# A change to a kernel

A Trainium2 kernel in raw Bass. Each change is traced through the code before it is run; then its result is given, and at the end why.

## The inputs

From the reference program:

~~~python
kernel_name = 'mk_decoder_postln_d2_seqx_r4_184c0b'
~~~

The reference program's inputs, by name, type and shape:

~~~text
x: float32 [1, 2048, 256]
ctx_768: float32 [1, 1601, 192]
L0_attn_conv_w: float32 [256, 1, 3, 3]
L0_attn_pe_w: float32 [256, 256]
L0_attn_qkv_w: float32 [768, 256]
L0_attn_out_w: float32 [256, 256]
L0_xattn_w_q: float32 [256, 1024]
L0_xattn_w_k: float32 [192, 1024]
L0_xattn_w_v: float32 [192, 1024]
L0_xattn_w_out: float32 [1024, 256]
L0_xattn_b_out: float32 [256]
L0_ffn_norm_weight: float32 [256]
L0_ffn_router_weight: float32 [16, 256]
L0_ffn_router_bias: float32 [16]
L0_ffn_fc1_weight: float32 [16, 1024, 256]
L0_ffn_fc1_bias: float32 [16, 1024]
L0_ffn_fc2_weight: float32 [16, 256, 1024]
L0_ffn_fc2_bias: float32 [16, 256]
L1_attn_wq: float32 [256, 2, 128]
L1_attn_wk: float32 [256, 2, 128]
L1_attn_wv: float32 [256, 2, 128]
L1_attn_wo: float32 [2, 128, 256]
L1_xattn_w_q: float32 [256, 256]
L1_xattn_b_q: float32 [256]
L1_xattn_w_k: float32 [192, 256]
L1_xattn_b_k: float32 [256]
L1_xattn_w_v: float32 [192, 256]
L1_xattn_b_v: float32 [256]
L1_xattn_w_o: float32 [256, 256]
L1_xattn_b_o: float32 [256]
L1_ffn_routing_token: float32 [256]
L1_ffn_gamma_light: float32 [256]
L1_ffn_w1_light: float32 [256, 128]
L1_ffn_b1_light: float32 [128]
L1_ffn_w2_light: float32 [128, 256]
L1_ffn_b2_light: float32 [256]
L1_ffn_gamma_heavy: float32 [256]
L1_ffn_w1_heavy: float32 [256, 1024]
L1_ffn_b1_heavy: float32 [1024]
L1_ffn_w2_heavy: float32 [1024, 256]
L1_ffn_b2_heavy: float32 [256]
~~~

## The kernel

This version passes the check below. Parts that the changes do not touch are left out, as marked.

~~~python
import concourse.bass as bass
import numpy as np
from concourse import mybir
from contextlib import ExitStack
F32 = mybir.dt.float32
BF16 = mybir.dt.bfloat16
F32R = mybir.dt.float32r
U32 = mybir.dt.uint32
ALU = mybir.AluOpType
ACT = mybir.ActivationFunctionType
AX = mybir.AxisListType
P = 128
T = 2048
D = 256
NT = T // P
DJ = D // P
CTX = 1601
DC = 192
CJ = 96
NC_ = (CTX + P - 1) // P
LAST = CTX - (NC_ - 1) * P
QG = 512
LN_EPS = 1e-5
BIG = 1e30
class Seq:
    def __init__(self, eng, sem):
        self.eng, self.sem, self.n = eng, sem, 0
    def __call__(self, ins):
        self.n += 1
        ins.then_inc(self.sem, 1)
        self.eng.wait_ge(self.sem, self.n)
# ... lines 32 to 37 left out
        def _(sp):
            for s in sems:
                sp.sem_inc(s, FIRST)
class Mem:
    def __init__(self, nc, ctx, sems):
        self.nc, self.ctx, self.sems = nc, ctx, sems
    def sb(self, name, shape, dt=F32):
        return self.ctx.enter_context(self.nc.sbuf_tensor(name, shape, dt))
    def ps(self, name, shape, dt=F32):
        return self.ctx.enter_context(self.nc.psum_tensor(name, shape, dt))
    def sem(self, name):
        self.sems.append(self.nc.alloc_semaphore(name=name))
        return self.sems[-1]
def l0_attention_heads(nc, A, G, sems):
    H, HD = 16, 16
    with ExitStack() as ctx:
# ... lines 54 to 83 left out
            def wait_emptied(eng, unit):
                x, n, j = unit
                if x == "v":
                    eng.wait_ge(s_vd if n % 2 else s_va, n // 2 + 1)
                else:
                    eng.wait_ge({"xs": s_xs, "q": s_q, "k": s_k}[x], 2 * n + j + 1)
# ... lines 90 to 104 left out
                def _(sp):
                    x_in = A["xT"].rearrange("(j p) t -> p j t", p=P)
                    sp.dma_start(xp[:, :, 1:515], x_in[:, :, 0:514]).then_inc(s_in, 16)
                    sp.dma_start(cw[:, :, :], A["conv"].rearrange("(j p) k -> p j k", p=P)).then_inc(s_cw, 16)
                    sp.dma_start(xp[:, :, 515:T + 1], x_in[:, :, 514:T]).then_inc(s_in2, 16)
                    sp.dma_start(pe[:, :, :], A["peT"].rearrange("(j p) n -> p j n", p=P)).then_inc(s_w, 16)
                    sp.dma_start(wqkv[:, :, :], A["qkvT"].rearrange("(j p) n -> p j n", p=P)).then_inc(s_w, 16)
                    sp.wait_ge(s_zero, 24)
                    sp.wait_ge(s_q, 2)
                    rows_of(sp, "q", range(16), first, s_first)
                    sp.wait_ge(s_k, 2)
                    rows_of(sp, "k", range(16), first, s_first)
                    sp.wait_ge(s_q, 8)
                    rows_of(sp, "q", range(16), rest, s_rest)
                    sp.wait_ge(s_k, 8)
                    rows_of(sp, "k", range(16), rest, s_rest)
                @block.gpsimd
                def _(pool):
                    nc.gpsimd.memset(xp[:, :, 0:1], 0.0).then_inc(s_edge, 1)
                    nc.gpsimd.memset(xp[:, :, T + 1:T + 2], 0.0).then_inc(s_edge, 1)
                    nc.gpsimd.memset(v1[:, :, :, HD:HD + 1], 1.0).then_inc(s_one, 1)
                    for c in range(16):
                        nc.gpsimd.memset(qT[:, c, :].bitcast(F32), 0.0).then_inc(s_zero, 1)
                    for c in range(8):
                        nc.gpsimd.memset(kT[:, c, :].bitcast(F32), 0.0).then_inc(s_zero, 1)
                    identities(nc, pool, G, s_set)
# ... lines 131 to 198 left out
                def _(act):
                    for n in range(4):
                        for j in range(DJ):
                            act.wait_ge(s_full, place["q", n, j] + 1)
                            nc.scalar.activation(qp[:, j, n * 512:(n + 1) * 512], bank(("q", n, j))[:, :], ACT.Copy)\
                                .then_inc(s_q, 1)
                    for t in range(0, NT, 2):
                        act.wait_ge(s_full, place["v", t, 0] + 1)
                        nc.scalar.activation(v1[:, t, :, 0:HD],
                                             bank(("v", t, 0))[:, 0:D].rearrange("p (c d) -> p c d", d=HD),
                                             ACT.Copy).then_inc(s_va, 1)
        with ExitStack() as c2:
# ... lines 211 to 233 left out
            with nc.Block() as block:
                @block.sync
                def _(sp):
                    sp.dma_start(G.xN[:, :, :], A["x"].rearrange("(t p) d -> p t d", p=P)).then_inc(G.s_x, 16)
# ... lines 238 to 288 left out
                def _(dve):
# ... lines 290 to 310 left out
                    def step(n, u):
                        first = isinstance(n, int) and n == 0
# ... lines 313 to 330 left out
                def _(pool):
                    def step(n, u):
                        pool.wait_ge(s_mx, n + 1)
                        pool.sem_inc(s_go, 1)
                        for half in range(2):
                            r = rows[u][:, half * 1024:(half + 1) * 1024]
                            nc.gpsimd.tensor_scalar(r, r, -1.0, mb[u][:, 0:1], ALU.mult, ALU.add).then_inc(s_df, 1)
                    run(pool, step)
                @block.scalar
                def _(act):
                    def step(n, u):
                        wait(act, s_o, n - NU + 1, n - NU)
                        for half in range(2):
                            act.wait_ge(s_tp, 2 * n + half + 1)
                            nc.scalar.activation(prT[u][:, half * 8:(half + 1) * 8, :], pP[half][:, :, :], ACT.Exp,
                                                 scale=-1.0 / HD ** 0.5).then_inc(s_ex, 1)
                    run(act, step)
# ... lines 348 to 350 left out
def setup(nc, m, G, sems):
    G.ident = m.sb("ident", [P, P])
    G.ident_b = m.sb("ident_b", [P, P], BF16)
    G.ones = m.sb("ones", [P, P])
    G.ones_b = m.sb("ones_b", [P, P], BF16)
    G.scratch = m.sb("scratch", [P, 1])
def identities(nc, pool, G, s_set):
    nc.gpsimd.memset(G.ident[:, :], 0.0).then_inc(s_set, 1)
# ... lines 359 to 361 left out
    nc.gpsimd.affine_select(out=G.ident[:, :], in_=G.ident[:, :], compare_op=ALU.not_equal, fill=1.0,
                            base=0, pattern=[[-1, P]], channel_multiplier=1).then_inc(s_set, 1)
# ... lines 364 to 417 stand in the diff
        w = m.sb("w_out0", [P, DJ, D])
        wv = m.sb("p0wv", [CJ, 2, 1024])
        oT = m.sb("oT0", [P, DJ, T])
        sd, rstd, eps = m.sb("p0sd", [P, NT]), m.sb("p0rstd", [P, NT]), m.sb("p0eps", [P, 1])
        st, mv = m.sb("p0st", [P, NT, 6]), m.sb("p0mv", [P, NT, 2])
        pX = [m.ps(f"pX{i}", [P, 2 * P], BF16) for i in range(2)]
        pY = [m.ps(f"pY{i}", [P, 2, D]) for i in range(2)]
        pZ = [m.ps(f"pZ{i}", [P, 2, D]) for i in range(2)]
        pV = [m.ps(f"p0pV{i}", [P, 512]) for i in range(2)]
        s_w, s_c, s_eps = m.sem("p0_w"), m.sem("p0_ctx"), m.sem("p0_eps")
        s_t, s_even, s_odd = m.sem("p0_rowsT"), m.sem("p0_evencopied"), m.sem("p0_oddcopied")
        s_v, s_vc, s_y, s_add, s_st, s_mv = (m.sem("p0" + k) for k in ("_v", "_vcopied", "_y", "_added", "_stats", "_meanvar"))
        s_sd, s_rs, s_nm, s_z, s_zc = (m.sem("p0" + k) for k in ("_dev", "_devinv", "_normed", "_xT", "_xTcopied"))
        oT_rc = oT[:, :, :].rearrange("p j (r c) -> p j c r", c=16)
        with nc.Block() as block:
            @block.sync
            def _(sp):
                sp.dma_start(wv[:, :, :], A["x0_wv"].rearrange("(j p) n -> p j n", p=CJ)).then_inc(s_c, 16)
                sp.dma_start(G.ctxT[:, :, :], A["ctxP"].rearrange("(j p) t -> p j t", p=CJ)).then_inc(s_c, 16)
                sp.dma_start(w[:, :, :], A["l0_out_wT"].rearrange("(j p) n -> p j n", p=P)).then_inc(s_w, 16)
# ... lines 438 to 529 left out
            def _(dve):
# ... lines 531 to 541 left out
                def normalised(c):
# ... lines 543 to 546 left out
                    for t in range(4 * c, 4 * c + 4):
                        nc.vector.tensor_scalar(G.xN[:, t, :], G.xN[:, t, :], mv[:, t, 0:1], rstd[:, t:t + 1],
                                                ALU.subtract, ALU.mult).then_inc(s_nm, 1)
                nc.vector.memset(eps[:, :], LN_EPS).then_inc(s_eps, 1)
                for c in range(1, 16, 2):
                    dve.wait_ge(s_t, c + 1)
# ... lines 553 to 563 left out
def l0_cross_heads(nc, A, G, sems):
    H, HD = 16, 64
    KV = CTX + 1
    NK = NC_
    GROUPS = (H // 2) * (T // QG)
    STEPS = GROUPS * NK
# ... lines 570 to 572 left out
    NP = 4
    def done(g, kt):
        if g < 0:
            return MX + AHEAD
        return min(GROUPS * MX, MX * (g + 1) + AHEAD + ((kt + 1) * MX) // NK)
# ... lines 578 to 597 stand in the diff
    for i in range(done(-1, 0)):
        first.append(("max", i))
        if i % 3 == 0 and i // 3 < len(later):
            first.append(later[i // 3])
# ... lines 602 to 608 stand in the diff
    with ExitStack() as ctx:
        m = Mem(nc, ctx, sems)
# ... lines 611 to 623 left out
        acc = [m.sb(f"x0acc{i}", [P, 2, QG]) for i in range(2)]
# ... lines 625 to 627 left out
        dn = m.sb("x0dn", [P, QG])
# ... lines 629 to 635 left out
        s_full, s_free = [m.sem(f"x0_slotfull{i}") for i in "012"], [m.sem(f"x0_slotfree{i}") for i in "012"]
        s_set, s_st, s_ex, s_pv = m.sem("x0_set"), m.sem("x0_scores"), m.sem("x0_exp"), m.sem("x0_values")
        s_hi, s_nm, s_sh, s_pa = m.sem("x0_high"), m.sem("x0_negmax"), m.sem("x0_shift"), m.sem("x0_added")
# ... lines 639 to 648 left out
        def wait_emptied(eng, name):
            eng.wait_ge(s_free[number[name] % 3], number[name] // 3 + 1)
# ... lines 651 to 657 left out
        with nc.Block() as block:
# ... lines 659 to 770 left out
                def unit(name):
                    if number[name] >= 3:
                        pe_.wait_ge(s_free[number[name] % 3], number[name] // 3)
                    {"q": project_q, "k": project_k, "v": project_v, "max": maximum, "shift": shift, "sum": total, "out": out}[name[0]](name)
# ... lines 775 to 822 left out
            def _(dve):
# ... lines 824 to 845 left out
                def shift(name):
# ... lines 847 to 863 left out
                def unit(name):
                    if name[0] in ("q", "k"):
                        low(name)
                    elif name[0] == "max":
                        maximum(name)
                    elif name[0] == "shift":
                        shift(name)
                    elif name[0] == "out":
                        added(name)
# ... lines 873 to 882 left out
                def statistics(t):
                    wait_emptied(dve, ("out", GROUPS - 4 + t // 4, t % 4 // 2))
                    nc.vector.bn_stats(G.st[:, t, :], G.xN[:, t, :]).then_inc(s_stat, 1)
                    dve.wait_ge(s_stat, t + 1)
                    nc.vector.bn_aggr(G.mv[:, t, :], G.st[:, t, :])
                for name in first:
                    unit(name)
                for n in range(STEPS):
# ... lines 891 to 893 left out
                    if g and 5 <= kt < 9:
                        reciprocals(g - 1, kt - 5)
                    elif g and kt == 9:
# ... lines 897 to 906 stand in the diff
                def high(name):
                    wait_filled(act, name)
                    if name[0] == "q":
                        if name[1] >= 3:
                            act.wait_ge(s_st, NK * (name[1] - 2))
                        dst, w = qh[name[1] % 3][:, :], QG
                    else:
                        c0, c1 = key_columns(name[2])
                        if name[1] >= 2:
                            act.wait_ge(s_st, 4 * NK * (name[1] - 1))
                        dst, w = kh[name[1] % 2][:, c0:c1], c1 - c0
                    nc.scalar.activation(dst, bank(name)[:, 0:w], ACT.Copy).then_inc(s_hi, 1)
# ... lines 919 to 924 left out
                def copy_out(g):
# ... lines 926 to 928 left out
                    nc.scalar.activation(oc[:, :], pO[:, :], ACT.Copy).then_inc(s_oc, 1)
                def exponentials(n):
                    r = rows(n % NK)
                    act.wait_ge(s_st, n + 1)
# ... lines 933 to 957 left out
def l1_cross_heads(nc, A, G, sems):
    H, HD, W = 16, 16, 32
# ... lines 960 to 962 left out
    HALVES = H
# ... lines 964 to 971 left out
        before = done(u, kt - 1) if kt else done(u - 1, STEPS - 1)
        return range(before, done(u, kt))
    def units_in(u, kt):
        units = []
# ... lines 976 to 992 left out
    last = [("norm", HALVES - 1), ("turn", 1, 2), ("turn", 1, 3)] + [("out", 1, c, b) for c in (2, 3) for b in range(2)]
    number, count = {}, 0
    first = [(x, 0, r) for x in ("k", "q") for r in range(4)] + [("v", t) for t in range(NC_)]
# ... lines 996 to 1004 left out
    with ExitStack() as ctx:
# ... lines 1006 to 1010 left out
        bias = m.sb("x1bias", [P, 4])
# ... lines 1012 to 1025 left out
        st, mv = m.sb("x1st", [P, NT, 6]), m.sb("x1mv", [P, NT, 2])
        sd, rstd, eps = m.sb("x1sd", [P, NT]), m.sb("x1rstd", [P, NT]), m.sb("x1eps", [P, 1])
# ... lines 1028 to 1031 left out
        s_full, s_free = [m.sem(f"x1_slotfull{i}") for i in "012"], [m.sem(f"x1_slotfree{i}") for i in "012"]
        s_st, s_ex, s_pv, s_oc = m.sem("x1_scores"), m.sem("x1_exp"), m.sem("x1_values"), m.sem("x1_outcopied")
        s_hi, s_nm, s_sh, s_row = m.sem("x1_high"), m.sem("x1_negmax"), m.sem("x1_shift"), m.sem("x1_onerow")
        s_stack = [m.sem(f"x1_stack{i}") for i in "01"]
        s_rc, s_wo, s_bo, s_res, s_eps = (m.sem("x1" + k) for k in ("_recip", "_wo", "_bo", "_biasadded", "_epsset"))
        s_bs, s_mv, s_sd, s_rs, s_nd = (m.sem("x1" + k) for k in ("_stats", "_meanvar", "_dev", "_devinv", "_normed"))
# ... lines 1038 to 1045 left out
        def wait_emptied(eng, name):
            eng.wait_ge(s_free[number[name] % 3], number[name] // 3 + 1)
# ... lines 1048 to 1053 left out
        with nc.Block() as block:
# ... lines 1055 to 1164 left out
                def unit(name):
                    if number[name] >= 3:
                        pe_.wait_ge(s_free[number[name] % 3], number[name] // 3)
                    {"q": project, "k": project, "v": project_v, "max": maximum, "shift": shift, "norm": norm,
                     "turn": turn, "out": out}[name[0]](name)
# ... lines 1170 to 1259 left out
                def unit(name):
                    if name[0] == "max":
                        maximum(name)
                    elif name[0] in ("q", "k"):
                        low(name)
                    elif name[0] == "shift":
                        shift(name)
                    elif name[0] == "norm":
                        norm(name)
                    elif name[0] == "out":
                        added(name)
# ... lines 1271 to 1314 left out
            def _(act):
# ... lines 1316 to 1352 left out
                def deviation(c):
                    g = slice(4 * c, 4 * c + 4)
                    act.wait_ge(s_mv, 4 * c + 4)
                    nc.scalar.activation(sd[:, g], mv[:, g, 1], ACT.Sqrt, bias=eps[:, :]).then_inc(s_sd, 1)
                act.wait_ge(s_eps, 1)
# ... lines 1358 to 1367 left out
                for u in range(HALVES):
                    for kt in range(STEPS):
                        exponentials(u, kt, 0)
                        for name in units_in(u, kt):
                            if name[0] in ("q", "k"):
                                high(name)
                            elif name[0] == "turn":
# ... lines 1375 to 1380 left out
                deviation(1)
                turned_rows(("turn", 1, 2))
# ... lines 1383 to 1389 stand in the diff
    NP = 4
    steps = [(x, u) for x in range(NX) for u in range(2 * (x // H) + 2)]
    start = [steps.index((x, 0)) for x in range(NX)] + [len(steps)]
# ... lines 1393 to 1399 stand in the diff
        return [("sum", x), ("out", x, 0), ("out", x, 1)]
    def units_of(x):
        units = maxima(x + 1) if x + 1 < NX else []
        if x >= 1:
            units = units + outputs(x - 1)
        ahead = project(x + 2) if x + 2 < NX else []
        units = units + ahead[:2]
        if x + 1 < NX:
            units.append(("shift", x + 1))
        units = units + ahead[2:]
        if x % 2 == 1 and x >= 3:
            units = units + [("x", (x - 3) // 2, 0), ("x", (x - 3) // 2, 1)]
        return units
    def units_in(n):
        x, u = steps[n]
        units, count = units_of(x), start[x + 1] - start[x]
        return units[u * len(units) // count:(u + 1) * len(units) // count]
    first = project(0) + maxima(0) + project(1) + [("shift", 0)]
    last = outputs(NX - 1) + [("x", NG - 1, 0), ("x", NG - 1, 1)]
# ... lines 1419 to 1421 left out
    with ExitStack() as ctx:
        m = Mem(nc, ctx, sems)
# ... lines 1424 to 1433 left out
        acc = [m.sb(f"a1acc{i}", [P, QG]) for i in range(2)]
        oc = [m.sb(f"a1oc{i}", [P, QG]) for i in range(2)]
        hm = m.sb("a1hm", [P, 4, NG])
        nm = [m.sb(f"a1nm{i}", [P, 4], BF16) for i in range(2)]
        shift = [m.sb(f"a1shift{i}", [1, QG], BF16) for i in range(2)]
        rs = [m.sb(f"a1rs{i}", [P, 4]) for i in range(2)]
# ... lines 1440 to 1445 stand in the diff
        s_full, s_free = [m.sem(f"a1_full{i}") for i in range(3)], [m.sem(f"a1_free{i}") for i in range(3)]
        s_w, s_wv, s_wo = [m.sem(f"a1_w{h}") for h in range(H)], m.sem("a1_wv"), m.sem("a1_wo")
        s_rot, s_set, s_eps = [m.sem(f"a1_tables{c}") for c in range(NG)], m.sem("a1_masks"), m.sem("a1_epsset")
        s_add, s_hi, s_lo = m.sem("a1_rotated"), m.sem("a1_high"), m.sem("a1_low")
        s_nm, s_st, s_ex, s_pv = (m.sem("a1" + k) for k in ("_negmax", "_scores", "_exp", "_values"))
        s_pa, s_oc, s_res = m.sem("a1_added"), m.sem("a1_outcopied"), m.sem("a1_residual")
        s_bs, s_mv, s_sd, s_rs, s_nd = (m.sem("a1" + k) for k in ("_stats", "_meanvar", "_dev", "_devinv", "_normed"))
# ... lines 1453 to 1456 left out
        def emptied(ins, name):
            ins.then_inc(s_free[number[name] % 3], 1)
        def wait_filled(eng, name):
            eng.wait_ge(s_full[number[name] % 3], number[name] // 3 + 1)
        def wait_emptied(eng, name):
            eng.wait_ge(s_free[number[name] % 3], number[name] // 3 + 1)
        def column(x, kt):
            return max(0, kt - 4 * (x // H)) * P
        def sums_done(n):
            total = 0
            for x, u in steps[:n]:
                total += 1 if u == 0 and x >= H else 2
            return total
        with nc.Block() as block:
            @block.sync
            def _(sp):
                def weights(h):
                    for j in range(DJ):
                        sp.dma_start(w[h][:, j, :, :], A["a1_w"][:, j * P:(j + 1) * P, h * HD:(h + 1) * HD]
                                     .rearrange("f p n -> p f n")).then_inc(s_w[h], 16)
                def tables(c):
# ... lines 1478 to 1490 stand in the diff
                nc.gpsimd.memset(mk[:, :], 0.0).then_inc(s_set, 1)
                pool.wait_ge(s_set, 2)
# ... lines 1493 to 1496 left out
                for n, (x, u) in enumerate(steps):
                    total, both = acc[x % 2], pr[n % NP]
                    done = sums_done(n)
                    pool.wait_ge(s_ex, n + 1)
                    if u == 0:
                        if x >= 2:
                            wait_filled(pool, ("sum", x - 2))
# ... lines 1504 to 1506 left out
                        else:
                            nc.gpsimd.tensor_copy(total[:, :], both[:, 0, :]).then_inc(s_pa, 1)
                    for a in range(2):
# ... lines 1510 to 1513 left out
                        nc.gpsimd.tensor_tensor(total[:, c:], total[:, c:], both[:, a, c:], ALU.add).then_inc(s_pa, 1)
            @block.tensor
            def _(pe_):
                def rotated(name):
                    kind, x = name
# ... lines 1519 to 1530 stand in the diff
                            mm = nc.tensor.matmul(bank(name)[:, i * D:(i + 1) * D], G.xT[:, j, t * P:(t + 1) * P],
                                                  wv[:, j, :], start=(j == 0), stop=(j == DJ - 1))
# ... lines 1533 to 1549 left out
                def shifts(name):
                    x = name[1]
                    pe_.wait_ge(s_nm, x + 1)
# ... lines 1553 to 1556 left out
                def total(name):
# ... lines 1558 to 1570 left out
                                              wo[:, x % H, :], start=True, stop=True)
                    filled(mm, name)
                def transposes(name):
# ... lines 1574 to 1580 stand in the diff
                    filled(mm, name)
                def unit(name):
# ... lines 1583 to 1589 stand in the diff
                    if u == 0:
                        pe_.wait_ge(s_lo, 2 * x + 2)
                        wait_emptied(pe_, ("shift", x))
                    if n >= 2:
                        pe_.wait_ge(s_ex, n - 1)
                    for a in range(2):
                        kt = 2 * u + a
                        c = min(column(x, kt), 2 * P)
                        keys, o = slice(kt * P, (kt + 1) * P), pST[n % 2][:, a, c:]
# ... lines 1599 to 1608 left out
                    mm.then_inc(s_st, 1)
# ... lines 1610 to 1636 left out
            def _(dve):
                def low(kind, x):
# ... lines 1639 to 1642 left out
                    dst = ql[h][g % 2][:, :] if kind == "q" else kl[h][:, here]
# ... lines 1644 to 1665 left out
                def maximum(name):
# ... lines 1667 to 1672 left out
                    if i == 3 and p == g:
                        for back in maxima(x)[-3:]:
                            wait_emptied(dve, back)
                        if x >= 2:
                            wait_filled(dve, ("shift", x - 2))
                        nc.vector.tensor_reduce(nm[x % 2][:, :], hm[:, :, 0:g + 1], AX.X, ALU.min).then_inc(s_nm, 1)
                def shifts(name):
                    x = name[1]
                    wait_filled(dve, name)
                    if x >= 2:
                        dve.wait_ge(s_st, start[x - 1])
                    emptied(nc.vector.tensor_copy(shift[x % 2][:, :], bank(name)[0:1, :]), name)
                def total(name):
                    wait_filled(dve, name)
                    emptied(nc.vector.reciprocal(rs[name[1] % 2][:, :],
                                                 bank(name)[:, 0:8].rearrange("p (i two) -> p i two", two=2)[:, :, 0]),
                            name)
                def out(name):
# ... lines 1691 to 1696 stand in the diff
                        t = 4 * (x // H) + 2 * b + i
                        ins = nc.vector.scalar_tensor_tensor(G.xN[:, t, :], bank(name)[:, i * D:(i + 1) * D],
                                                             rs[x % 2][:, 2 * b + i:2 * b + i + 1], G.xN[:, t, :],
                                                             ALU.mult, ALU.add)
                    emptied(ins, name)
                def statistics(c):
                    for t in range(4 * c, 4 * c + 4):
                        wait_emptied(dve, ("out", H * c + 1, t % 4 // 2))
                        nc.vector.bn_stats(st[:, t, :], G.xN[:, t, :]).then_inc(s_bs, 1)
                        dve.wait_ge(s_bs, t + 1)
                        nc.vector.bn_aggr(mv[:, t, :], st[:, t, :]).then_inc(s_mv, 1)
                def normalised(c):
                    g = slice(4 * c, 4 * c + 4)
                    dve.wait_ge(s_sd, c + 1)
                    nc.vector.reciprocal(rstd[:, g], sd[:, g]).then_inc(s_rs, 1)
                    dve.wait_ge(s_rs, c + 1)
# ... lines 1713 to 1726 stand in the diff
                        elif u == 1:
                            normalised((x - 3) // 2)
                    for name in units_in(n):
                        unit(name)
                for name in last[:3]:
                    unit(name)
                statistics(NG - 1)
                normalised(NG - 1)
            @block.scalar
            def _(act):
                def high(name):
# ... lines 1738 to 1740 left out
                    if kind == "q" and x >= 4:
                        act.wait_ge(s_st, start[x - 3])
                    dst = qh[h][g % 2][:, :] if kind == "q" else kh[h][:, g * QG:(g + 1) * QG]
                    nc.scalar.activation(dst, ta["qk".index(kind)][:, :], ACT.Copy).then_inc(s_hi, 1)
                def value_rows(name):
                    t = 2 * name[1]
                    wait_filled(act, name)
                    emptied(nc.scalar.activation(v_all[:, t:t + 2, :], bank(name)[:, :]
                                                 .rearrange("p (t d) -> p t d", t=2), ACT.Copy), name)
                def transposed(name):
# ... lines 1751 to 1753 left out
                    emptied(nc.scalar.activation(G.xT[:, :, t * P:(t + 2) * P], bank(name)[:, :]
                                                 .rearrange("p (j n) -> p j n", j=DJ), ACT.Copy), name)
                def unit(name):
                    if name[0] in ("qs", "ks"):
# ... lines 1758 to 1765 stand in the diff
                    nc.scalar.activation(sd[:, g], mv[:, g, 1], ACT.Sqrt, bias=eps[:, :]).then_inc(s_sd, 1)
                def copy_out(x):
# ... lines 1768 to 1770 left out
                    nc.scalar.activation(oc[x % 2][:, :], pO[:, :], ACT.Copy).then_inc(s_oc, 1)
                def exponentials(n):
                    x, u = steps[n]
                    g = x // H
                    act.wait_ge(s_st, n + 1)
# ... lines 1776 to 1782 left out
                    for a in range(2):
                        c = column(x, 2 * u + a)
# ... lines 1785 to 1796 stand in the diff
                        unit(name)
                copy_out(NX - 1)
                deviation(NG - 1)
                for name in last[3:]:
                    unit(name)
def l0_moe(nc, A, G, sems, rows_d, acc_d):
    E, CAP, F = 16, P, 1024
    FT = F // P
    W = D + E
    AW = D + 1
    SLOTS, ROWS, BIASES = 6, 4, 4
    with ExitStack() as ctx:
        m = Mem(nc, ctx, sems)
# ... lines 1810 to 1826 left out
        with ExitStack() as c1:
# ... lines 1828 to 1833 left out
            eps = m1.sb("m_eps", [P, 1])
# ... lines 1835 to 1837 left out
            sd = m1.sb("m_sd", [P, NT])
            rstd = m1.sb("m_rstd", [P, NT])
# ... lines 1840 to 1862 left out
                def _(sp):
                    sp.dma_start(nw[:, :], A["moe_nw"].partition_broadcast(P)).then_inc(s_in, 16)
                    sp.dma_start(rw[:, :, :], A["moe_rwT"].rearrange("(j p) n -> p j n", p=P)).then_inc(s_in, 16)
                    sp.dma_start(rb[:, :], A["moe_rb"]).then_inc(s_in, 16)
                    sp.dma_start(b1[:, :], A["moe_b1"]).then_inc(s_b1, 16)
                    sp.wait_ge(s_z, 1)
                    for q in range(4):
                        sp.dma_start(acc_d[512 * q:512 * q + 512, :].rearrange("(t p) n -> p t n", p=P),
                                     zero[:, :, :]).then_inc(s_out, 16)
                    for e in range(SLOTS):
                        load_w1(sp, e)
                        load_w2(sp, e)
                    for e in range(BIASES):
                        load_b2(sp, e)
                    sp.wait_ge(s_pr, NT)
                    sp.dma_start(rows_d.rearrange("(t p) n -> p t n", p=P), xr[:, :, :]).then_inc(s_out, 16)
                    sp.wait_ge(s_out, 80)
                @block.gpsimd
                def _(pool):
                    nc.gpsimd.memset(zero[:, :, :], 0.0).then_inc(s_z, 1)
# ... lines 1883 to 2019 left out
        with ExitStack() as c2:
# ... lines 2021 to 2032 left out
            with nc.Block() as block:
                @block.sync
                def _(sp):
                    for e in range(SLOTS, E):
                        sp.wait_ge(s_h, 2 * (e - SLOTS + 1))
                        load_w1(sp, e)
                        sp.wait_ge(s_y, e - SLOTS + 1)
                        load_w2(sp, e)
                        b = e - SLOTS + BIASES
                        sp.wait_ge(s_yb, b - BIASES + 1)
                        load_b2(sp, b)
                    for b in range(E - SLOTS + BIASES, E):
                        sp.wait_ge(s_yb, b - BIASES + 1)
                        load_b2(sp, b)
                @block.gpsimd
                def _(pool):
                    def gather(e):
                        nc.gpsimd.indirect_dma_start(
                            xe[e % ROWS][:, :], None, rows_d, bass.IndirectOffsetOnAxis(ic[e][:, 0:1], 0)
                        ).then_inc(s_ga[e % ROWS], 16)
                    for e in range(ROWS):
                        gather(e)
                    for e in range(E):
                        pool.wait_ge(s_ct, e + 1)
                        pool.wait_ge(s_gt, e + 1)
                        if e:
                            pool.wait_ge(s_sc, 16 * e)
                        nc.gpsimd.indirect_dma_start(
                            acc_d, bass.IndirectOffsetOnAxis(ic[e][:, 0:1], 0), ct[e % 2][:, :], None,
                            compute_op=ALU.add).then_inc(s_sc, 16)
                        if e + ROWS < E:
                            gather(e + ROWS)
                    pool.wait_ge(s_sc, 16 * E)
# ... lines 2066 to 2106 left out
                def _(act):
                    act.wait_ge(s_b1, 16)
                    for e in range(E):
                        if e >= 2:
                            act.wait_ge(s_y, e - 1)
                        for f in range(FT):
                            act.wait_ge(s_h, 2 * e + f // 4 + 1)
                            nc.scalar.activation(hT[e % 2][:, f, :], pH[e % 2][f // 4][:, f % 4, :], ACT.Gelu,
                                                 bias=b1[:, e * FT + f:e * FT + f + 1]).then_inc(s_g, 1)
                @block.vector
                def _(dve):
# ... lines 2118 to 2125 left out
                    for e in range(E):
# ... lines 2127 to 2132 left out
                        nc.vector.tensor_copy(ct[e % 2][:, D:AW], gate).then_inc(s_gt, 1)
                        dve.wait_ge(s_y, e + 1)
                        dve.wait_ge(s_b2[e % BIASES], 16 * (e // BIASES + 1))
                        nc.vector.tensor_tensor(yb[e % 2][:, :], pY[e % 2][:, :], b2[e % BIASES][:, :], ALU.add)\
                            .then_inc(s_yb, 1)
# ... lines 2138 to 2177 stand in the diff
    UNITS = 4 * (1 + FT)
    EPS, INV = 0.1, 10.0
# ... lines 2180 to 2184 left out
    ENDS = [sum(SPANS[:r + 1]) - 1 for r in range(len(SPANS))]
# ... lines 2186 to 2191 left out
        for _ in range(4 if i in ENDS else 1):
# ... lines 2193 to 2209 left out
    with ExitStack() as ctx:
# ... lines 2211 to 2216 left out
        ex = m.sb("f_ex", [P, NT + 1])
# ... lines 2218 to 2238 left out
        st, mv = m.sb("g_st", [P, NT, 6]), m.sb("g_mv", [P, NT, 2])
        sd, rstd, eps = m.sb("g_sd", [P, NT]), m.sb("g_rstd", [P, NT]), m.sb("g_eps", [P, 1])
        pX = [m.ps(f"g_pX{i}", [P, 2 * P]) for i in range(2)]
        pH = [m.ps(f"g_pH{i}", [P, 512]) for i in range(2)]
        pY = [m.ps(f"g_pY{i}", [P, 2 * D]) for i in range(3)]
# ... lines 2244 to 2248 left out
        s_c, s_z, s_zd, s_fin = (m.sem("f" + k) for k in ("_chain", "_z", "_zdram", "_score"))
        s_sq, s_nr, s_ri, s_xn, s_tr, s_xt, s_sw = (
            m.sem("g" + k) for k in ("_squares", "_norm", "_inverse", "_xn", "_transposed", "_xnT", "_w1scaled"))
        s_h, s_g, s_y, s_ev, s_pre, s_yh, s_yl = (
            m.sem("g" + k) for k in ("_hidden", "_gelu", "_y", "_yout", "_biaslight", "_biasheavy", "_light"))
        s_x, s_st, s_mv, s_sd, s_rs, s_nm, s_eps, s_od = (
            m.sem("g" + k) for k in ("_x", "_st", "_mv", "_sd", "_rs", "_normed", "_eps", "_outdma"))
# ... lines 2256 to 2488 left out
def decoder(nc, A, out):
    G = Shared()
    rows_d = nc.dram_tensor("rows_d", (T, D + 16), F32, kind="Internal").ap()
    acc_d = nc.dram_tensor("acc_d", (T, D + 1), F32, kind="Internal").ap()
    z_d = nc.dram_tensor("z_d", (T,), F32, kind="Internal").ap()
    sems = []
    with ExitStack() as ctx:
        m = Mem(nc, ctx, sems)
        setup(nc, m, G, sems)
        G.o_nat = m.sb("o_nat", [P, NT, D], BF16)
        G.xN = m.sb("g_xN", [P, NT, D])
        G.s_x = m.sem("p0_x")
        l0_attention_heads(nc, A, G, sems)
        G.xT = m.sb("g_xT", [P, DJ, T])
        G.st, G.mv = m.sb("g_lnst", [P, NT, 6]), m.sb("g_lnmv", [P, NT, 2])
        with ExitStack() as c0:
            m0 = Mem(nc, c0, sems)
            G.ctxT = m0.sb("x0ctxT", [CJ, 2, CTX + 1])
            G.v_all = m0.sb("x0v", [P, NC_, 1024])
            l0_attention_out(nc, A, G, sems)
            l0_cross_heads(nc, A, G, sems)
        l0_moe(nc, A, G, sems, rows_d, acc_d)
# ... lines 2511 to 2517 stand in the diff
class Shared:
    pass
# ... lines 2520 to 2567 left out
~~~

## The check

Each version is built for the chip and then run in the instruction-level simulator with its race detector on. The run must end, and the outputs must be finite and agree with the reference within bounds. A version can fail by a data race, a semaphore race, a deadlock, NaN or inf, wrong values, a read of memory that it has not written, or a refusal by the build. The simulator fills memory that was never written with NaN and refuses most reads of bytes that still belong to an earlier tile.

## Change 1, to the kernel above

~~~diff
--- before.py
+++ after.py
@@ -364,54 +364,6 @@
     pool.wait_ge(s_set, 4)
     nc.gpsimd.tensor_copy(G.ident_b[:, :], G.ident[:, :]).then_inc(s_set, 1)
     pool.wait_ge(s_set, 5)
-def residual_norm(nc, m, G, name, pY, s_y, s_free, add=None):
-    st = m.sb(name + "_st", [P, NT, 6])
-    mv = m.sb(name + "_mv", [P, NT, 2])
-    sd = m.sb(name + "_sd", [P, NT])
-    rstd = m.sb(name + "_rstd", [P, NT])
-    eps = m.sb(name + "_eps", [P, 1])
-    s_st, s_mv, s_sd, s_rs, s_nm = (m.sem(name + k) for k in ("_st", "_mv", "_sd", "_rs", "_normed"))
-    s_eps = m.sem(name + "_eps")
-    def vector(dve):
-        nc.vector.memset(eps[:, :], LN_EPS).then_inc(s_eps, 1)
-        for t in range(NT):
-            if add is not None:
-                add(dve, t).then_inc(s_free, 1)
-            else:
-                dve.wait_ge(s_y, t + 1)
-                nc.vector.tensor_tensor(G.xN[:, t, :], pY[t % 2][:, 0:D], G.xN[:, t, :], ALU.add).then_inc(s_free, 1)
-            dve.wait_ge(s_free, t + 1)
-            nc.vector.bn_stats(st[:, t, :], G.xN[:, t, :]).then_inc(s_st, 1)
-            dve.wait_ge(s_st, t + 1)
-            nc.vector.bn_aggr(mv[:, t, :], st[:, t, :]).then_inc(s_mv, 1)
-        dve.wait_ge(s_sd, 1)
-        nc.vector.reciprocal(rstd[:, :], sd[:, :]).then_inc(s_rs, 1)
-        dve.wait_ge(s_rs, 1)
-        for t in range(NT):
-            nc.vector.tensor_scalar(G.xN[:, t, :], G.xN[:, t, :], mv[:, t, 0:1], rstd[:, t:t + 1],
-                                    ALU.subtract, ALU.mult).then_inc(s_nm, 1)
-    def scalar(act):
-        act.wait_ge(s_mv, NT)
-        act.wait_ge(s_eps, 1)
-        nc.scalar.activation(sd[:, :], mv[:, :, 1], ACT.Sqrt, bias=eps[:, :]).then_inc(s_sd, 1)
-    return vector, scalar, s_nm
-def transpose_rows(nc, m, name, src, dst, pX, s_src, ident):
-    s_t, s_c = m.sem(name + "_t"), m.sem(name + "_c")
-    def tensor(pe_):
-        for t in range(NT):
-            if s_src is not None:
-                pe_.wait_ge(s_src, t + 1)
-            if t >= 2:
-                pe_.wait_ge(s_c, t - 1)
-            for j in range(DJ):
-                mm = nc.tensor.transpose(pX[t % 2][:, j * P:(j + 1) * P], src[:, t, j * P:(j + 1) * P], ident[:, :])
-            mm.then_inc(s_t, 1)
-    def scalar(act):
-        for t in range(NT):
-            act.wait_ge(s_t, t + 1)
-            nc.scalar.activation(dst(t), pX[t % 2][:, :].rearrange("p (j n) -> p j n", j=DJ), ACT.Copy)\
-                .then_inc(s_c, 1)
-    return tensor, scalar, s_c
 def l0_attention_out(nc, A, G, sems):
     with ExitStack() as ctx:
         m = Mem(nc, ctx, sems)
@@ -578,20 +530,22 @@
     def units_in(g, kt):
         units = []
         before = done(g, kt - 1) if kt else done(g - 1, NK - 1)
-        if kt == 1 and g + 2 < GROUPS:
-            units.append(("q", g + 2))
-        if kt == 3 and g >= 1:
-            units.append(("sum", g - 1))
-        if kt >= 11 and g >= 1:
-            units.append(("out", g - 1, kt - 11))
-        if g // 4 + 1 < H // 2 and g % 4 < 2 and kt in (5, 9):
-            units.append(("k", g // 4 + 1, 2 * (g % 4) + kt // 9))
         for i in range(before, done(g, kt)):
             units.append(("max", i))
             if i % MX == 3 and i > MX:
                 units.append(("shift", i // MX - 1))
         if done(g, kt) == GROUPS * MX > before:
             units.append(("shift", GROUPS - 1))
+        if kt == 1 and g + 2 < GROUPS:
+            units.append(("q", g + 2))
+        if kt == 3 and g >= 1:
+            units.append(("sum", g - 1))
+        if kt == 11 and g >= 1:
+            units.append(("out", g - 1, 0))
+        if kt == 0 and g >= 2:
+            units.append(("out", g - 2, 1))
+        if g // 4 + 1 < H // 2 and g % 4 < 2 and kt in (5, 9):
+            units.append(("k", g // 4 + 1, 2 * (g % 4) + kt // 9))
         return units
     first = [("k", 0, r) for r in range(4)] + [("q", 0), ("q", 1)]
     later = [("v", t, a) for t in range(6, NC_) for a in range(2)]
@@ -602,7 +556,7 @@
         if i == MX + 3:
             first.append(("shift", 0))
     number, count = {}, 0
-    last = [("sum", GROUPS - 1), ("out", GROUPS - 1, 0), ("out", GROUPS - 1, 1)]
+    last = [("out", GROUPS - 2, 1), ("sum", GROUPS - 1), ("out", GROUPS - 1, 0), ("out", GROUPS - 1, 1)]
     for name in first + [n for g in range(GROUPS) for kt in range(NK) for n in units_in(g, kt)] + last:
         number[name] = count
         count += 1
@@ -897,10 +851,11 @@
                         normalise(g - 1)
                     if g >= GROUPS - 2 and kt < 4:
                         statistics(4 * (g - GROUPS + 2) + kt)
+                unit(last[0])
                 for i in range(4):
                     reciprocals(GROUPS - 1, i)
                 normalise(GROUPS - 1)
-                for name in last[1:]:
+                for name in last[2:]:
                     unit(name)
             @block.scalar
             def _(act):
@@ -1383,7 +1338,7 @@
                 turned_rows(("turn", 1, 3))
                 deviation(2)
                 deviation(3)
-def l1_self_attention(nc, A, G, sems):
+def l1_self_attention(nc, A, G, sems, acc_d):
     H, HD = 2, 128
     NG = T // QG
     NX = NG * H
@@ -1393,7 +1348,9 @@
     def project(x):
         g = x // H
         units = [(k, x) for k in ("q", "qs", "k", "ks")]
-        return units + ([("v", 2 * g), ("v", 2 * g + 1)] if x % H == 0 else [])
+        if x % H == 0:
+            return [("z", g, 0), ("z", g, 1)] + units + [("v", 2 * g), ("v", 2 * g + 1)]
+        return units
     def maxima(x):
         return [("max", x, i, p) for i in range(4) for p in range(x // H + 1)]
     def outputs(x):
@@ -1440,6 +1397,13 @@
         mq, mk = m.sb("a1mq", [P, P], BF16), m.sb("a1mk", [P, P], BF16)
         st, mv = m.sb("a1st", [P, NT, 6]), m.sb("a1mv", [P, NT, 2])
         sd, rstd, eps = m.sb("a1sd", [P, NT]), m.sb("a1rstd", [P, NT]), m.sb("a1eps", [P, 1])
+        ex = m.sb("m3_acc", [P, NT, D + 1])
+        fl, dn, rd = m.sb("m3_none", [P, NT]), m.sb("m3_den", [P, NT]), m.sb("m3_inv", [P, NT])
+        st3, mv3 = m.sb("m3_st", [P, NT, 6]), m.sb("m3_mv", [P, NT, 2])
+        sd3, rstd3 = m.sb("m3_sd", [P, NT]), m.sb("m3_rstd", [P, NT])
+        s_ex3 = [m.sem(f"m3_acc{c}") for c in range(NG)]
+        s_d3, s_r3, s_b3, s_mv3, s_sd3, s_rs3, s_nd3 = (m.sem("m3" + k) for k in (
+            "_chain", "_added", "_stats", "_meanvar", "_dev", "_devinv", "_normed"))
         pM = [m.ps(f"a1pM{i}", [P, 512]) for i in range(3)]
         pST = [m.ps(f"a1pST{i}", [P, 2, QG]) for i in range(2)]
         pO = m.ps("a1pO", [P, QG])
@@ -1478,13 +1442,20 @@
                     here = slice(c * QG, (c + 1) * QG)
                     sp.dma_start(cos[:, here], A["cos"][:, here]).then_inc(s_rot[c], 16)
                     sp.dma_start(sin[:, here], A["sin"][:, here]).then_inc(s_rot[c], 16)
+                def expert_sums(c):
+                    sp.dma_start(ex[:, 4 * c:4 * c + 4, :], acc_d[c * QG:(c + 1) * QG, :]
+                                 .rearrange("(t p) n -> p t n", p=P)).then_inc(s_ex3[c], 16)
+                expert_sums(0)
                 weights(0)
+                expert_sums(1)
                 tables(0)
                 sp.dma_start(wv[:, :, :], A["a1_wv"].rearrange("(j p) n -> p j n", p=P)).then_inc(s_wv, 16)
                 weights(1)
                 sp.dma_start(wo[:, :, :], A["a1_wo"].rearrange("(h p) n -> p h n", p=P)).then_inc(s_wo, 16)
                 for c in range(1, NG):
                     tables(c)
+                    if c >= 2:
+                        expert_sums(c)
             @block.gpsimd
             def _(pool):
                 nc.gpsimd.memset(mq[:, :], 0.0).then_inc(s_set, 1)
@@ -1519,12 +1490,16 @@
                     g, h = x // H, x % H
                     part = {"q": 0, "qs": 1, "k": 2, "ks": 3}[kind]
                     pe_.wait_ge(s_w[h], 32)
+                    wait_emptied(pe_, ("z", g, 0))
+                    wait_emptied(pe_, ("z", g, 1))
                     for j in range(DJ):
                         mm = nc.tensor.matmul(bank(name)[:, :], w[h][:, j, part, :], G.xT[:, j, g * QG:(g + 1) * QG],
                                               start=(j == 0), stop=(j == DJ - 1))
                     filled(mm, name)
                 def value_rows(name):
                     pe_.wait_ge(s_wv, 16)
+                    wait_emptied(pe_, ("z", name[1] // 2, 0))
+                    wait_emptied(pe_, ("z", name[1] // 2, 1))
                     for i in range(2):
                         t = 2 * name[1] + i
                         for j in range(DJ):
@@ -1574,7 +1549,7 @@
                     _, c, b = name
                     for i in range(2):
                         t = 4 * c + 2 * b + i
-                        pe_.wait_ge(s_nd, t + 1)
+                        pe_.wait_ge(s_nd if name[0] == "x" else s_nd3, t + 1)
                         for j in range(DJ):
                             mm = nc.tensor.transpose(bank(name)[:, j * 2 * P + i * P:j * 2 * P + (i + 1) * P],
                                                      G.xN[:, t, j * P:(j + 1) * P], G.ident[:, :])
@@ -1583,7 +1558,8 @@
                     if number[name] >= 3:
                         pe_.wait_ge(s_free[number[name] % 3], number[name] // 3)
                     {"q": rotated, "qs": rotated, "k": rotated, "ks": rotated, "v": value_rows, "max": maximum,
-                     "shift": shifts, "sum": total, "out": out, "x": transposes}[name[0]](name)
+                     "shift": shifts, "sum": total, "out": out, "x": transposes,
+                     "z": transposes}[name[0]](name)
                 def scores(n):
                     x, u = steps[n]
                     g, h = x // H, x % H
@@ -1691,6 +1667,7 @@
                     _, x, b = name
                     wait_filled(dve, name)
                     wait_emptied(dve, ("sum", x))
+                    dve.wait_ge(s_nd3, 4 * (x // H) + 4)
                     if x % H:
                         wait_emptied(dve, ("out", x - 1, b))
                     for i in range(2):
@@ -1713,14 +1690,47 @@
                     for t in range(4 * c, 4 * c + 4):
                         nc.vector.tensor_scalar(G.xN[:, t, :], G.xN[:, t, :], mv[:, t, 0:1], rstd[:, t:t + 1],
                                                 ALU.subtract, ALU.mult).then_inc(s_nd, 1)
+                def expert_rows(c):
+                    g = slice(4 * c, 4 * c + 4)
+                    dve.wait_ge(s_ex3[c], 16)
+                    nc.vector.tensor_scalar(fl[:, g], ex[:, g, D], 0.0, None, ALU.is_le).then_inc(s_d3, 1)
+                    dve.wait_ge(s_d3, 3 * c + 1)
+                    nc.vector.tensor_tensor(dn[:, g], fl[:, g], ex[:, g, D], ALU.add).then_inc(s_d3, 1)
+                    dve.wait_ge(s_d3, 3 * c + 2)
+                    nc.vector.reciprocal(rd[:, g], dn[:, g]).then_inc(s_d3, 1)
+                    dve.wait_ge(s_d3, 3 * c + 3)
+                    for t in range(4 * c, 4 * c + 4):
+                        nc.vector.scalar_tensor_tensor(G.xN[:, t, :], ex[:, t, 0:D], rd[:, t:t + 1], G.xN[:, t, :],
+                                                       ALU.mult, ALU.add).then_inc(s_r3, 1)
+                        dve.wait_ge(s_r3, t + 1)
+                        nc.vector.bn_stats(st3[:, t, :], G.xN[:, t, :]).then_inc(s_b3, 1)
+                        dve.wait_ge(s_b3, t + 1)
+                        nc.vector.bn_aggr(mv3[:, t, :], st3[:, t, :]).then_inc(s_mv3, 1)
+                def expert_normalised(c):
+                    g = slice(4 * c, 4 * c + 4)
+                    dve.wait_ge(s_sd3, c + 1)
+                    nc.vector.reciprocal(rstd3[:, g], sd3[:, g]).then_inc(s_rs3, 1)
+                    dve.wait_ge(s_rs3, c + 1)
+                    for t in range(4 * c, 4 * c + 4):
+                        nc.vector.tensor_scalar(G.xN[:, t, :], G.xN[:, t, :], mv3[:, t, 0:1], rstd3[:, t:t + 1],
+                                                ALU.subtract, ALU.mult).then_inc(s_nd3, 1)
                 def unit(name):
-                    if name[0] not in ("v", "x"):
+                    if name[0] not in ("v", "x", "z"):
                         {"q": straight, "qs": swapped, "k": straight, "ks": swapped, "max": maximum, "shift": shifts,
                          "sum": total, "out": out}[name[0]](name)
                 nc.vector.memset(eps[:, :], LN_EPS).then_inc(s_eps, 1)
+                expert_rows(0)
+                expert_normalised(0)
+                expert_rows(1)
                 for name in first:
                     unit(name)
+                expert_normalised(1)
                 for n, (x, u) in enumerate(steps):
+                    if x in (1, 2):
+                        if u == 0:
+                            expert_rows(x + 1)
+                        elif u == 1:
+                            expert_normalised(x + 1)
                     if x % 2 == 1 and x >= 3:
                         if u == 0:
                             statistics((x - 3) // 2)
@@ -1758,8 +1768,12 @@
                         high(name)
                     elif name[0] == "v":
                         value_rows(name)
-                    elif name[0] == "x":
+                    elif name[0] in ("x", "z"):
                         transposed(name)
+                def expert_deviation(c):
+                    g = slice(4 * c, 4 * c + 4)
+                    act.wait_ge(s_mv3, 4 * c + 4)
+                    nc.scalar.activation(sd3[:, g], mv3[:, g, 1], ACT.Sqrt, bias=eps[:, :]).then_inc(s_sd3, 1)
                 def deviation(c):
                     g = slice(4 * c, 4 * c + 4)
                     act.wait_ge(s_mv, 4 * c + 4)
@@ -1785,12 +1799,18 @@
                         ins = nc.scalar.activation(pr[n % NP][:, a, c:], pST[n % 2][:, a, c:], ACT.Exp, scale=1.0 / HD)
                     ins.then_inc(s_ex, 1)
                 act.wait_ge(s_eps, 1)
-                for name in first:
+                expert_deviation(0)
+                for name in first[:2]:
+                    unit(name)
+                expert_deviation(1)
+                for name in first[2:]:
                     unit(name)
                 for n, (x, u) in enumerate(steps):
                     exponentials(n)
                     if u == 0 and x >= 1:
                         copy_out(x - 1)
+                    if u == 0 and x in (1, 2):
+                        expert_deviation(x + 1)
                     if u == 0 and x % 2 == 1 and x >= 3:
                         deviation((x - 3) // 2)
                     for name in units_in(n):
@@ -2138,40 +2158,6 @@
                         dve.wait_ge(s_yb, e + 1)
                         nc.vector.tensor_scalar(ct[e % 2][:, 0:D], yb[e % 2][:, :], gate, None, ALU.mult)\
                             .then_inc(s_ct, 1)
-        with ExitStack() as c3:
-            m3 = Mem(nc, c3, sems)
-            acc = m3.sb("m_acc", [P, NT, AW])
-            fl = m3.sb("m_fl", [P, NT])
-            den = m3.sb("m_den", [P, NT])
-            rd = m3.sb("m_rd", [P, NT])
-            pZ = [m3.ps(f"m_pZ{i}", [P, 2 * P]) for i in range(2)]
-            s_a, s_d, s_free = m.sem("m3_acc"), m.sem("m3_chain"), m.sem("m3_added")
-            def add(dve, t):
-                return nc.vector.scalar_tensor_tensor(G.xN[:, t, :], acc[:, t, 0:D], rd[:, t:t + 1], G.xN[:, t, :],
-                                                      ALU.mult, ALU.add)
-            ln_dve, ln_act, s_nm = residual_norm(nc, m3, G, "m3", None, None, s_free, add)
-            xt_pe, xt_act, _ = transpose_rows(nc, m3, "m3x", G.xN, lambda t: G.xT[:, :, t * P:(t + 1) * P], pZ,
-                                              s_nm, G.ident)
-            with nc.Block() as block:
-                @block.sync
-                def _(sp):
-                    sp.dma_start(acc[:, :, :], acc_d.rearrange("(t p) n -> p t n", p=P)).then_inc(s_a, 16)
-                @block.vector
-                def _(dve):
-                    seq = Seq(dve, s_d)
-                    dve.wait_ge(s_a, 16)
-                    gs = acc[:, :, D]
-                    seq(nc.vector.tensor_scalar(fl[:, :], gs, 0.0, None, ALU.is_le))
-                    seq(nc.vector.tensor_tensor(den[:, :], fl[:, :], gs, ALU.add))
-                    seq(nc.vector.reciprocal(rd[:, :], den[:, :]))
-                    ln_dve(dve)
-                @block.scalar
-                def _(act):
-                    ln_act(act)
-                    xt_act(act)
-                @block.tensor
-                def _(pe_):
-                    xt_pe(pe_)
 def l1_ffn(nc, A, G, sems, z_d, out_d):
     LH, F, NSEL = 128, 1024, 256
     FT = F // P
@@ -2511,7 +2497,7 @@
         nc.clear_and_free_semaphores(sems)
         nc.all_engine_barrier()
         sems.clear()
-        l1_self_attention(nc, A, G, sems)
+        l1_self_attention(nc, A, G, sems, acc_d)
         with nc.sbuf_tensor("heads1", [P, NT, D], F32) as G.heads:
             l1_cross_heads(nc, A, G, sems)
         l1_ffn(nc, A, G, sems, z_d, out)
~~~

### Trace

1. Hunks in order.
 - `residual_norm` and `transpose_rows` are deleted.
 - `l0_cross_heads`: `units_in` lists max/shift first; `("out", g-1, 1)` moves from kt 12 to kt 0 of the next group; `last` gains `("out", GROUPS - 2, 1)`; the DVE tail runs `unit(last[0])` and then `last[2:]`.
 - `l1_self_attention`: takes `acc_d`; `project` gains "z" units; new buffers `ex`, `fl`, `dn`, `rd`, `st3`, `mv3`, `sd3`, `rstd3` and 11 semaphores; DMAs of `acc_d`; waits on z in `rotated` and `value_rows`; `transposes` picks `s_nd3`; `out` waits `s_nd3`; DVE gains `expert_rows`/`expert_normalised`; ACT gains `expert_deviation`.
 - `l0_moe` loses block c3; the call passes `acc_d`.

2. Deleted helpers: does a printed line still call them? Both printed calls stood in c3, which goes too. Hidden lines cannot be checked; no printed line fails.

3. Coverage of out in `l0_cross_heads`. H=16 and T/QG=4, so GROUPS=32; NK=(1601+127)//128=13. `("out", g-1, 0)` for g=1..31 gives 0..30, and `last` adds 31. `("out", g-2, 1)` for g=2..31 gives 0..29; `last` adds 30 and 31. Each name occurs once, and `number` is built from the same lists that the units walk.

4. `statistics(t)` runs at g=30 and 31, kt 0..3. At g=30, kt=2, t=2, it waits for `("out", 28, 1)`, which the DVE handles at (30, 0), two steps earlier. At g=31, kt=2 it needs `("out", 29, 1)`, handled at (31, 0). At kt 0 and 1 it needs half 0, from kt 11 of the group before. No self-wait arises.

5. Does the later out lose its operand? `normalise(g-1)` runs at kt 9 of g. The out of g-2, half 1, is consumed by the DVE at kt 0 of g, and its fill shows that PE's read is over. In the tail `unit(last[0])` precedes `normalise(GROUPS - 1)`. The DVE skipped the sum as `last[1:]` before; it is now index 1, so `last[2:]` is right. The guard of ACT's `oc` in `copy_out` is in lines left out, so it stays undecided.

6. Max before q at kt 1: could a max need q(g+2) before it is listed? `first` holds only q 0 and 1 and already runs MX+AHEAD maxima, so AHEAD does not pass MX. Need for group g+2 at kt 1 would take AHEAD + 2·MX//13 above MX; AHEAD itself is left out. Placing sum after the maxima of kt 3 leaves fewer units behind it in the three-slot ring, so a wait on its slot comes no earlier.

7. c3 took a DMA, a chain, a norm and transposes. Is the `acc_d` read still after the scatters? The previous block's Pool ends with `pool.wait_ge(s_sc, 16 * E)`, and semaphore clearing and an `all_engine_barrier` stand between. The Trainium skill's DMA page says data has landed once the full increment has arrived; 16·16=256 covers all the scatters. The shape (T, 257) matches `ex` [P,16,257], four tiles per piece, each piece with its own semaphore.

8. Space: `ex` is 16·257·4=16448 bytes and the rest 832, about 17 KiB. Buffer sizes are partly left out, so no total can be formed. PSUM is unchanged: 3+4+1=8 banks.

9. `expert_rows(0)`: `s_d3` reaches 1, 2, 3 with a wait after each; for c=3 the thresholds are 10, 11, 12. The calls run c=0,1,2,3, so the counts agree. Each tile's add, stats and aggregate is waited through `s_r3` and `s_b3` at t+1. The Trainium skill's VectorE page warns that a same-engine read after write is unsafe without a wait; `mv3` read in `expert_normalised` is ordered through `s_mv3`, ACT's Sqrt and `s_sd3`. `rstd3` has `s_rs3`. `eps` is covered by `act.wait_ge(s_eps, 1)` ahead of `expert_deviation(0)`.

10. Start-up cycle? DVE: rows 0, then waits `s_sd3`≥1. ACT's deviation(0) needs `s_mv3`≥4, already counted. DVE normalises 0 (`s_nd3`=4) and runs rows 1. PE z(0,0) needs 2 and z(0,1) needs 4. ACT copies both into `xT`, then deviation(1) needs `s_mv3`≥8, given before DVE enters `first`. q0 waits for both z emptied. DVE normalises 1 after `first`, and z(1,·) is first met in step 0. No cycle.

11. Middle: at x=1, u=0 DVE runs rows 2 before its units; ACT's deviation(2) follows `copy_out(0)`; DVE normalises 2 at (1,1). ACT's wait needs only DVE having ended `units_in(1)`, and DVE's wait is on ACT's preceding step, as the existing deviation at x=3 is arranged. x=1 has u=0,1; x=2 has four steps. z(2,·) comes in `units_of(2)`, when `s_nd3` 12 has already been issued in DVE order; z(3,·) in `units_of(4)` needs 16, given at x=2.

12. Does the longer list push a shift too late? For x=0: 4 maxima, 2 z, shift at index 6, total 13; step 1 begins at 13//2=6. The old list had 11 units, with step 1 beginning at 5 and the shift at 6: also step 1. For x=2 the total is 20 and index 13 falls in u=2 (10..14), where the old 18 put it in u=3 (from 13). For x=4, index 17 of 24 over six steps is u=4. No shift is later than it was.

13. `xT` and `xN` hazards. q, k and v reads of group g wait for both z emptied; v index//2 gives g. `out(x)` writes `xN` after `s_nd3`≥4g+4. PE reads those rows in z before its later out matmul; the TensorE page says matmuls complete in program order, so the out fill covers the read. The later "x" units overwrite `xT` only after PE has passed the projections of that group.

14. Ring: z takes a slot through the common `number`, `bank` and `s_free`; transposes fill 512 fp32 columns, one bank; ACT's `transposed` frees it, and DVE's `unit` excludes "z". Reuse is still chained by `s_free` of number−3.

15. Weighing: no fault follows from the printed lines. The riskiest new access is the projections' read of `G.xT`, closed by `wait_emptied(pe_, ("z", g, 1))` and its twin. What remains is the hidden `oc` guard and the space total. The forecast is a pass.

Verdict before the run: it passes the check (chance of passing: 80 in 100).

### Result

The version passed the check. It also gave the right result on a Trainium2 chip.

## Why change 1 passed

A near version failed with a data race:

~~~text
RaceCondition: Single-core race (core 0)
WRITE(g_xT) without proper synchronization with prior op READ(g_xT) which is PE instruction #15462, but this WRITE is only synchronized with PE instructions through #15457.
Prior Instruction I-29218 :  PE Matmult wait:S[a1_w0]>=32 out=[dt.float32@a1pM2_set:[[512, 128], [1, 512]]] in=[dt.float32@g_xT_set:[[4096, 128], [1, 512]], dt.float32@a1w0_set:[[1024, 128], [1, 128]]] start_tensor_calc=True stop_tensor_calc=False tile_size=(128, 128) tile_position=(0, 0) 
[cut]
~~~

From that version to this one:

~~~diff
--- before.py
+++ after.py
@@ -1491,4 +1491,6 @@
                     part = {"q": 0, "qs": 1, "k": 2, "ks": 3}[kind]
                     pe_.wait_ge(s_w[h], 32)
+                    wait_emptied(pe_, ("z", g, 0))
+                    wait_emptied(pe_, ("z", g, 1))
                     for j in range(DJ):
                         mm = nc.tensor.matmul(bank(name)[:, :], w[h][:, j, part, :], G.xT[:, j, g * QG:(g + 1) * QG],
@@ -1497,4 +1499,6 @@
                 def value_rows(name):
                     pe_.wait_ge(s_wv, 16)
+                    wait_emptied(pe_, ("z", name[1] // 2, 0))
+                    wait_emptied(pe_, ("z", name[1] // 2, 1))
                     for i in range(2):
                         t = 2 * name[1] + i
~~~

Change 1 makes PE transpose the normalised rows inside `l1_self_attention` as "z" units; ACT then copies them into `G.xT`, which the projections read. Before, those copies were made in the removed block, with `nc.all_engine_barrier()` ahead of the call.

The easiest place to break is a projection starting before ACT has copied. `first` begins z(0,0), z(0,1), q: numbers 0, 1, 2. Since `number[name] >= 3` is false for q, the slot wait does not hold it, and `pe_.wait_ge(s_w[h], 32)` only shows that the weights landed. `wait_emptied(pe_, ("z", g, 0))` and its twin hold PE until ACT's `emptied(...)` copies are done. `value_rows` carries the same pair.

The near version differs only in lacking those four lines. Its message names a PE Matmult reading `g_xT` with `wait:S[a1_w0]>=32`, into `a1pM2`, and a later unsynchronised WRITE to `g_xT`. The read is likely q of x=0, whose number 2 fits slot 2. The write is likely ACT's copy for z: the message does not print it. ACT waits for the transposes, not for the projection behind them. On a chip PE could read old bytes; not run. The deciding rule, that a write on one engine needs synchronization with another engine's read of the same bytes, is the message's; that engines synchronize through semaphores is the Trainium skill's overview's. The four waits come from the code.

The trace in hindsight. Step 13 decided it: "q, k and v reads of group g wait for both z emptied", the very lines the near version lacks, and step 15 named that as the riskiest access. The recounts agree: 16448 and 832 bytes, thresholds 10 to 12, and shift index 6 of 13, 13 of 20 and 17 of 24. Steps 5, 6 and 8 rested on left-out lines: the `oc` guard, AHEAD and the space total. The build and the simulator pass settle the total, and find no fault from the other two. The chip run gave the right result.

To carry over. When a producer moves from an earlier barriered block into the block of its consumers, check that each consumer waits for the final copy by the other engine. A weights semaphore, or a slot wait that is skipped for the first units, does not cover it.
